# A change to a kernel

A Trainium2 kernel in raw Bass. Each change is traced through the code before it is run; then its result is given, and at the end why.

## The inputs

From the reference program:

~~~python
kernel_name = 'mk_gnn_ffn_d2_gnn_r8_6d3f58'
~~~

The reference program's inputs, by name, type and shape:

~~~text
x: float32 [1250, 512]
src: int32 [41250]
dst: int32 [41250]
edge_attr_512: float32 [41250, 512]
L0_gnn_Wm: float32 [512, 512]
L0_gnn_bm: float32 [512]
L0_gnn_Wu: float32 [512, 1024]
L0_gnn_bu: float32 [512]
L0_gnn_gamma: float32 [512]
L0_gnn_beta: float32 [512]
L0_ffn_router_w: float32 [8, 512]
L0_ffn_w1_all: float32 [8, 256, 512]
L0_ffn_b1_all: float32 [8, 256]
L0_ffn_w2_all: float32 [8, 512, 256]
L0_ffn_b2_all: float32 [8, 512]
L1_gnn_eps: float32 []
L1_gnn_W1: float32 [512, 1024]
L1_gnn_b1: float32 [1024]
L1_gnn_g1: float32 [1024]
L1_gnn_be1: float32 [1024]
L1_gnn_W2: float32 [1024, 512]
L1_gnn_b2: float32 [512]
L1_gnn_g2: float32 [512]
L1_gnn_be2: float32 [512]
L1_ffn_gfc1_w: float32 [512, 512]
L1_ffn_gfc1_b: float32 [512]
L1_ffn_gfc2_w: float32 [8, 512]
L1_ffn_gfc2_b: float32 [8]
L1_ffn_W1: float32 [256, 512]
L1_ffn_b1: float32 [256]
L1_ffn_W2: float32 [512, 256]
L1_ffn_b2: float32 [512]
L1_ffn_ln_g: float32 [512]
L1_ffn_ln_b: float32 [512]
L1_ffn_tv_W1: float32 [8, 256, 512]
L1_ffn_tv_b1: float32 [8, 256]
L1_ffn_tv_W2: float32 [8, 512, 256]
L1_ffn_tv_b2: float32 [8, 512]
L1_ffn_tv_ln_g: float32 [8, 512]
L1_ffn_tv_ln_b: float32 [8, 512]
~~~

## The kernel

This version passes the check below. Parts that the changes do not touch are left out, as marked.

~~~python
from contextlib import ExitStack
import concourse.bass as bass
from concourse import mybir
F32 = mybir.dt.float32
F32R = mybir.dt.float32r
F16 = mybir.dt.float16
BF16 = mybir.dt.bfloat16
I32 = mybir.dt.int32
U32 = mybir.dt.uint32
ALU = mybir.AluOpType
ACT = mybir.ActivationFunctionType
AX = mybir.AxisListType.X
P = 128
NODES, D, EDGES = 1250, 512, 41250
TILES, TP = 10, 125
KT = D // P
GROUP = 4
GROUPS = -(-EDGES // (GROUP * P))
CHUNKS = GROUPS * GROUP
EXPERTS, FF = 8, 256
HID = 1024
EPS = 1e-5
MERGE = 0.03
COLS = [(0, 417), (417, 417), (834, 416)]
NC3 = len(COLS)
BANKS = 8
VEC = {}
_at = 0
for _name, _n in [("bm", 4), ("moe_b1", 16), ("b1", 8), ("g1", 8), ("be1", 8), ("b2", 4), ("g2", 4),
                  ("be2", 4), ("gfc1_b", 4)]:
    VEC[_name] = (_at, _at + _n)
    _at += _n
NVEC = _at
def psum_jobs():
    jobs = [("deg", q) for q in range(3)]
    jobs += [("agg_in", c, f) for c in range(NC3) for f in range(KT)]
    jobs += [("agg", c, o) for c in range(NC3) for o in range(KT)]
    for t in range(TILES + 2):
        if t < TILES:
            jobs.append(("update", t))
        if t >= 2:
            jobs.append(("h1_T", t - 2))
    jobs.append(("router",))
    for e in range(EXPERTS):
        jobs += [("moe_hidden", e, m, c) for m in range(2) for c in range(NC3)]
        jobs += [("moe_out", e, t) for t in range(TILES)]
    jobs += [("gate_T", q) for q in range(3)]
    jobs += [("moe_bias", t) for t in range(TILES)]
    jobs += [("gin", c, f) for c in range(NC3) for f in range(KT)]
    jobs += [("up", h, c) for h in range(8) for c in range(NC3)]
    jobs += [("down", o, c) for o in range(KT) for c in range(NC3)]
    for t in range(TILES + 2):
        if t < TILES:
            jobs.append(("gin_T", t))
        if t >= 2:
            jobs.append(("h3_T", t - 2))
    jobs += [("gate_hidden", o, c) for o in range(KT) for c in range(NC3)]
    jobs += [("gates",)] + [("rows", r) for r in range(3)] + [("b1m",)]
    jobs += [("ffn_hidden", m, c) for m in range(2) for c in range(NC3)]
    jobs += [("ffn_out", t) for t in range(TILES)]
    return {job: n for n, job in enumerate(jobs)}
def norm_calls():
    calls = [("h0", t) for t in range(TILES)]
    for t in range(TILES):
        calls += [("update", t), ("x1", t)]
    calls += [("x2", t) for t in range(TILES)] + [("up", h) for h in range(8)] + [("down", h) for h in range(KT)]
    calls += [("x3", t) for t in range(TILES)] + [("y", t) for t in range(TILES)]
    return {call: n for n, call in enumerate(calls)}
def gnn_ffn_kernel(nc, a, out):
    job_number = psum_jobs()
    norm_number = norm_calls()
    with ExitStack() as ctx:
        def sb(name, shape, dt=F32):
            return ctx.enter_context(nc.sbuf_tensor(name, shape, dt))
        def sem(name):
            return ctx.enter_context(nc.semaphore(name))
        XR = sb("X", [P, TILES * D])
        H = sb("H", [TP, TILES, D])
        HT = sb("HT", [P, KT, NODES])
        AT = sb("AT", [P, TILES * NODES])
        U = sb("U", [P, 8 * NODES])
        W = sb("W", [P, 8192])
        rows = sb("rows", [TP, 3, D])
        hi = sb("hi", [P, GROUP, D], F32R)
        lo = sb("lo", [P, GROUP, D], F32R)
# ... lines 86 to 88 left out
        small = sb("small", [P, 208])
        rng = sb("rng", [2, 16], I32)
        AT3 = AT[0:TP, :].rearrange("p (s n) -> p s n", s=TILES)
        def view(region, at, parts, *shape):
            n = 1
            for s in shape:
                n *= s
            v = region[0:parts, at:at + n]
            if len(shape) == 2:
                return v.rearrange("p (a b) -> p a b", a=shape[0])
            return v
        X = view(XR, 0, TP, TILES, D)
        ZT = view(U, 0, P, KT, NODES)
        UP = KT * NODES
        a_row = view(U, UP, TP, NODES)
# ... lines 104 to 134 left out
        UT = view(U, 0, P, 8, NODES)
        eyeps = view(U, UP + 3900, TP, TP)
        w_msg = view(W, 0, P, KT, D)
        w_upd = view(W, 2048, P, 8, D)
        upd = [view(U, s * D, TP, D) for s in range(2)]
        act_out = [view(U, (2 + s) * D, TP, D) for s in range(2)]
        deg_eye = view(U, UP, TP, TILES, TP)
        moe_w1 = [view(U, UP + s * 1024, P, KT, FF) for s in range(2)]
        moe_w2 = [view(W, s * 1024, P, 2, D) for s in range(2)]
        w1 = view(W, 4096, P, KT, HID)
        w2 = view(W, 0, P, 8, D)
        tv_w1 = view(AT, 0, P, EXPERTS, KT * FF)
        gfc1 = view(AT, 8192, P, KT, D)
        ffn_w1 = view(AT, 10240, P, KT * FF)
        ffn_w2 = view(AT, 11264, P, 2 * D)
        tv_w2 = view(W, 0, P, EXPERTS, 2 * D)
        tv_rows = view(U, UP, EXPERTS + 1, FF + 3 * D)
        gfc2 = view(U, UP + 1800, P, KT, EXPERTS)
        gfc2_b = view(U, UP + 1840, 1, EXPERTS)
        gB9 = view(U, UP + 1900, EXPERTS + 1, 2, TP)
        ghmB = view(U, 4000, P, KT, P)
        ffn_hidden = view(U, 0, P, 2, NODES)
        psum = [ctx.enter_context(nc.psum_tensor(f"psum{b}", [P, 512], F32)) for b in range(BANKS)]
        ln_st = sb("ln_st", [TP, TILES, 6])
        ln_mv = sb("ln_mv", [TP, TILES, 2])
        ln_rs = sb("ln_rs", [TP, TILES])
        ln_ve = sb("ln_ve", [TP, TILES])
        bn_scale = sb("bn_scale", [P, 12])
        bn_shift = sb("bn_shift", [P, 12])
        degp = sb("degp", [TP, 3, TILES])
        deg = sb("deg", [TP, TILES])
        zeros = sb("zeros", [P, D], BF16)
        ch_stats = small[:, 16:34]
        ch_mv = small[:, 34:36]
        ch_rstd = small[:, 36:37]
# ... lines 170 to 177 left out
        pair_b1 = small[:, 74:78]
        eps1 = small[0:TP, 68:69]
        eps_in = small[0:TP, 69:70]
        last_first = small[0:TILES, 70:72]
        lo_n = small[0:TILES, 72:74]
        ones = small[:, 80:208]
        def Q(t):
            return job_number[t]
# ... lines 186 to 202 left out
        a_copied, s_copied, a_T, s_T, aT_copied, sT_copied = (
            [sem(f"{n}{p}") for p in range(2)] for n in ("a_copied", "s_copied", "a_T", "s_T", "aT_copied", "sT_copied"))
# ... lines 205 to 209 left out
        deg_diag = sem("deg_diag")
        var_ready, inv_std_ready = sem("var_ready"), sem("inv_std_ready")
        agg_ready, gelu_in, gelu_done = sem("agg_ready"), sem("gelu_in"), sem("gelu_done")
        h1_ready, pair_b1_set = sem("h1_ready"), sem("pair_b1_set")
        logits_in, exp_done, gate_ready = sem("logits_in"), sem("exp_done"), sem("gate_ready")
        diag_done, xh_done, bias_done = sem("diag_done"), sem("xh_done"), sem("bias_done")
        h2_ready, h3_ready = sem("h2_ready"), sem("h3_ready")
        up_norm, up_done = sem("up_norm"), sem("up_done")
        down_norm, down_done = sem("down_norm"), sem("down_done")
# ... lines 219 to 221 left out
        def slots(eng, n, *rings):
            half = eng.snap((n % 2) * GROUP, min_val=0, max_val=GROUP)
            return [[ring[:, bass.ds(half + j, 1), :].rearrange("p a d -> p (a d)") for j in range(GROUP)]
                    for ring in rings]
# ... lines 226 to 256 left out
        def full(eng, job, loops=0):
            n = Q(job)
            eng.wait_ge(bank_full[n % BANKS], loops + (n // BANKS + 1))
        def emptied(eng, job):
            n = Q(job)
            eng.wait_ge(bank_free[n % BANKS], n // BANKS + 1)
        def bank(job):
            return psum[Q(job) % BANKS]
        def frees(ins, job):
            ins.then_inc(bank_free[Q(job) % BANKS], 1)
        def tile(ap, t):
            return ap[:, :, t * TP:(t + 1) * TP]
        block = ctx.enter_context(nc.Block())
        @block.sync
        def _(sp):
            sp.dma_start(idx, a["edges"]).then_inc(idx_in, 16)
            for t in range(TILES):
                sp.dma_start(H[:, t, :], a["x"][t * TP:(t + 1) * TP, :]).then_inc(x_in, 16)
            sp.dma_start(vec[:, :], a["vec"]).then_inc(vec_in, 16)
            sp.dma_start(eps_in, a["eps"].broadcast_to([TP, 1])).then_inc(vec_in, 16)
            sp.dma_start(router_w[:, :, :], a["router_w"]).then_inc(landed["router_w"], 16)
            sp.dma_start(w_msg, a["w_msg"]).then_inc(wmsg_in, 16)
            for r in range(3):
                sp.dma_start(rows[:, r, :], a["rows"][r:r + 1, :].broadcast_to([TP, D])).then_inc(rows_in, 16)
            def load_tile(groups, t, p, u):
                def group(index, n, which):
                    rows_in_slot, = slots(sp, n, edge_rows)
                    for j in range(GROUP):
                        sp.wait_ge(hi_ready[j], n)
                        sp.wait_ge(lo_ready[j], n)
                        sp.dma_start(rows_in_slot[j],
                                     a["edge_attr"][bass.ds(index * (GROUP * P) + j * P, P), :])\
                          .then_inc(rows_landed[j], 16)
                groups.walk(t, group)
            Groups(sp, load_tile)
            for p in range(2):
                sp.wait_ge(s_T[p], TILES // 2 + 1)
            sp.dma_start(w_upd, a["w_upd"]).then_inc(wupd_in, 16)
            sp.wait_ge(agg_ready, NC3 * KT)
            for t in range(TILES):
                sp.dma_start(X[:, t, :], a["x"][t * TP:(t + 1) * TP, :]).then_inc(x_in, 16)
            full(sp, ("update", TILES - 1))
            for s in range(2):
                sp.dma_start(moe_w1[s], a["moe_w1"][s]).then_inc(moe_in[s], 16)
                sp.dma_start(moe_w2[s], a["moe_w2"][s]).then_inc(moe_in[s], 16)
            sp.dma_start(w1, a["w1"]).then_inc(landed["w1"], 16)
            sp.dma_start(moe_b2, a["moe_b2"]).then_inc(landed["moe_b2"], 16)
            with sp.Fori(0, EXPERTS // 2 - 1) as pair:
                for s in range(2):
                    full(sp, ("moe_out", s, TILES - 1), loops=pair * 4)
                    sp.dma_start(moe_w1[s], a["moe_w1"][bass.ds(pair * 2 + (2 + s), 1), :, :, :].rearrange("e p k f -> p (e k) f"))\
                      .then_inc(moe_in[s], 16)
                    sp.dma_start(moe_w2[s], a["moe_w2"][bass.ds(pair * 2 + (2 + s), 1), :, :, :].rearrange("e p k f -> p (e k) f"))\
                      .then_inc(moe_in[s], 16)
            full(sp, ("moe_out", EXPERTS - 1, TILES - 1))
            sp.dma_start(w2, a["w2"]).then_inc(landed["w2"], 16)
            full(sp, ("gin", NC3 - 1, KT - 1))
            sp.dma_start(gfc1, a["gfc1"]).then_inc(landed["tv_w1"], 16)
            sp.dma_start(tv_w1, a["tv_w1"]).then_inc(landed["tv_w1"], 16)
            sp.dma_start(ffn_w1, a["ffn_w1"]).then_inc(landed["tv_w1"], 16)
            sp.dma_start(ffn_w2, a["ffn_w2"]).then_inc(landed["tv_w1"], 16)
            full(sp, ("down", KT - 1, NC3 - 1))
            sp.dma_start(tv_rows, a["tv_rows"]).then_inc(landed["ffn_small"], 16)
            sp.dma_start(gfc2, a["gfc2"]).then_inc(landed["ffn_small"], 16)
            sp.dma_start(gfc2_b, a["gfc2_b"]).then_inc(landed["ffn_small"], 16)
            sp.dma_start(tv_w2, a["tv_w2"]).then_inc(landed["tv_w2"], 16)
            for t in range(TILES):
                sp.wait_ge(out_ready, t + 1)
                sp.dma_start(out[t * TP:(t + 1) * TP, :], X[:, t, :]).then_inc(stored, 16)
            sp.wait_ge(stored, 16 * TILES)
        @block.gpsimd
        def _(pl):
# ... lines 329 to 343 left out
            def inv_std(name, i):
                pl.wait_ge(var_ready, norm_number[name, i] + 1)
                if name in ("up", "down"):
                    o, v = ch_rstd, ch_ve
                else:
                    o, v = ln_rs[:, i:i + 1], ln_ve[:, i:i + 1]
                pl.tensor_tensor(o, v, minus_half[0:v.shape[0], :], ALU.pow).then_inc(inv_std_ready, 1)
# ... lines 351 to 353 left out
                def group(index, n, which):
                    rows_in_slot, = slots(pl, n, edge_rows)
                    for j in range(0, GROUP, 2):
                        pl.wait_ge(chunk_done[j], n + 1)
                        pl.wait_ge(hi_ready[j], n + 1)
                        pl.tensor_tensor(lo[:, j, :], rows_in_slot[j], hi[:, j, :].bitcast(F32),
                                         ALU.subtract).then_inc(lo_ready[j], 1)
# ... lines 361 to 367 left out
            full(pl, ("update", TILES - 1))
            pl.wait_ge(pool, 3)
            pl.tensor_scalar(eyeps, ident[0:TP, 0:TP], eps1, None, ALU.mult).then_inc(pool, 1)
            pl.wait_ge(pool, 4)
            for t in range(TILES):
                d = AT3[:, t, t * TP:(t + 1) * TP]
                pl.tensor_tensor(d, d, eyeps, ALU.add).then_inc(diag_done, 1)
            for t in range(TILES):
                inv_std("x2", t)
            for t in range(TILES):
                pl.wait_ge(h2_ready, t + 1)
                pl.tensor_tensor(X[:, t, :], X[:, t, :], H[:, t, :], ALU.add).then_inc(xh_done, 1)
            for name, n_out in (("up", 8), ("down", KT), ("x3", TILES)):
                for h in range(n_out):
# ... lines 382 to 392 left out
        def _(ac):
# ... lines 394 to 398 left out
            def copy_counts(q, p, u, t):
                c, w = COLS[q]
                nc.scalar.activation(a_row[:, c:c + w], psum[4 * p + 1 + q][0:TP, 0:w], ACT.Copy,
                                     accum_out=degp[:, q, bass.ds(t, 1)]).then_inc(a_copied[p], 1)
            def copy_counts_T(q, p, u, t):
                s = min(4, TILES - 4 * q)
                nc.scalar.activation(AT3[:, 4 * q:4 * q + s, bass.ds(t * TP, TP)],
                                     psum[4 * p + 1 + q][0:TP, 0:s * TP].rearrange("p (s n) -> p s n", s=s),
                                     ACT.Copy).then_inc(aT_copied[p], 1)
            def split_tile(groups, t, p, u):
                before = not (isinstance(t, int) and t == 0)
                bp, bu = 1 - p, (u if p else u - 1)
                prev = t - 1
                def group(index, n, which):
                    rows_in_slot, hot = slots(ac, n, edge_rows, dst_hot)
                    def first_part(j):
                        ac.wait_ge(rows_landed[j], n * 16)
                        ac.wait_ge(chunk_done[j], n + 1)
                        nc.scalar.activation(hi[:, j, :], rows_in_slot[j], ACT.Copy).then_inc(hi_ready[j], 1)
                    def target(j):
                        ac.wait_ge(hot_ready[j], n + 1)
                        nc.scalar.activation(dst_hot_r[:, j, 0:TP], hot[j][:, 0:TP], ACT.Copy).then_inc(dst_ready[j], 1)
                    def move_previous(j):
                        if before and which == 0:
                            if j == 0:
                                ac.wait_ge(chunk_done[GROUP - 1], n + 1)
                                ac.wait_ge(a_T[p], u)
                            copy_counts(j, bp, bu, prev)
                        if before and which == 1:
                            if j == 0:
                                ac.wait_ge(a_T[bp], bu + 1)
                            copy_counts_T(j, bp, bu, prev)
                    first_part(0)
                    for j in range(GROUP):
                        if j < GROUP - 1:
                            first_part(j + 1)
                        target(j)
                        if j < 3:
                            move_previous(j)
                groups.walk(t, group)
            for j in range(GROUP):
                ac.sem_inc(hi_ready[j], 1)
                ac.sem_inc(dst_ready[j], 1)
            for p in range(2):
                ac.sem_inc(a_copied[p], 3)
                ac.sem_inc(aT_copied[p], 3)
            groups = Groups(ac, split_tile)
            ac.wait_ge(chunk_done[GROUP - 1], ac.snap(groups.done, min_val=1, max_val=GROUPS * TILES) + 1)
            ac.wait_ge(a_T[0], TILES // 2 + 1)
            for q in range(3):
                copy_counts(q, 1, TILES // 2, TILES - 1)
            ac.wait_ge(a_T[1], TILES // 2 + 1)
            for q in range(3):
                copy_counts_T(q, 1, TILES // 2, TILES - 1)
            for q in range(3):
                w = min(4, TILES - 4 * q) * TP
                full(ac, ("deg", q))
                frees(nc.scalar.activation(degB[:, q * 500:q * 500 + w], bank(("deg", q))[:, 0:w], ACT.Copy), ("deg", q))
            for t in range(TILES + 2):
                if t < TILES:
                    emptied(ac, ("update", t))
                    nc.scalar.activation(act_out[t % 2], upd[t % 2], ACT.Gelu).then_inc(gelu_done, 1)
# ... lines 461 to 483 left out
                job = ("gate_T", q)
                full(ac, job)
                frees(nc.scalar.activation(gateT[:, q * 500:q * 500 + w], bank(job)[0:EXPERTS, 0:w], ACT.Copy), job)
            for q, (c, w) in enumerate(COLS):
                for f in range(KT):
                    job = ("gin", q, f)
                    full(ac, job)
                    frees(nc.scalar.activation(HT[:, f, c:c + w], bank(job)[:, 0:w], ACT.Copy), job)
            for name, arr, n_out, normed, finished, off, bvec in (
                    ("up", UT, 8, up_norm, up_done, 0, "b1"), ("down", HT, KT, down_norm, down_done, 8, "b2")):
                b0 = VEC[bvec][0]
# ... lines 495 to 531 left out
        def _(ve):
# ... lines 533 to 536 left out
            def settle():
                ve.wait_ge(dve, steps[0])
            def chain(ins):
                did(ins)
                settle()
            def layer_norm_stats(src, t):
                chain(nc.vector.bn_stats(ln_st[:, t, :], src))
                chain(nc.vector.bn_aggr(ln_mv[:, t, :], ln_st[:, t, :]))
                nc.vector.tensor_scalar(ln_ve[:, t:t + 1], ln_mv[:, t, 1:2], EPS, None, ALU.add).then_inc(var_ready, 1)
            def normalize(dst, src, name, t):
                ve.wait_ge(inv_std_ready, norm_number[name, t] + 1)
                return nc.vector.tensor_scalar(dst, src, ln_mv[:, t, 0:1], ln_rs[:, t:t + 1], ALU.subtract, ALU.mult)
# ... lines 549 to 582 left out
            def copy_sums(p, u):
                nc.vector.tensor_copy(s_row, psum[4 * p][0:TP, :]).then_inc(s_copied[p], 1)
            def copy_sums_T(p, t):
                nc.vector.tensor_copy(ZT[:, :, bass.ds(t * TP, TP)],
                                      psum[4 * p][:, 0:KT * TP].rearrange("p (k n) -> p k n", k=KT)).then_inc(sT_copied[p], 1)
# ... lines 588 to 591 left out
                def group(index, n, which):
                    rows_in_slot, hot, hot_src = slots(ve, n, edge_rows, dst_hot, src_hot)
                    def one_hots(j):
                        ve.wait_ge(chunk_done[j], n)
                        at = index * GROUP + j
                        nc.vector.tensor_scalar(hot_src[j], iota[:, :], src_f[:, bass.ds(at, 1)], None, ALU.is_equal)
                        nc.vector.tensor_scalar(hot[j][:, 0:TP], iota[:, bass.ds(t * TP, TP)],
                                                dst_f[:, bass.ds(at, 1)], None, ALU.is_equal).then_inc(hot_ready[j], 1)
                    def rest_part(j):
                        ve.wait_ge(chunk_done[j], n + 1)
                        ve.wait_ge(hi_ready[j], n + 1)
                        nc.vector.tensor_tensor(lo[:, j, :], rows_in_slot[j], hi[:, j, :].bitcast(F32),
                                                ALU.subtract).then_inc(lo_ready[j], 1)
                    for j in range(3):
                        one_hots(j)
                    rest_part(1)
                    if before and which == 0:
                        ve.wait_ge(chunk_done[GROUP - 1], n + 1)
                        ve.wait_ge(s_T[p], u)
                        copy_sums(bp, bu)
                    if before and which == 1:
                        ve.wait_ge(s_T[bp], bu + 1)
                        copy_sums_T(bp, prev)
                    one_hots(3)
                    rest_part(3)
# ... lines 617 to 624 left out
            groups = Groups(ve, hot_tile)
            ve.wait_ge(chunk_done[GROUP - 1], ve.snap(groups.done, min_val=1, max_val=GROUPS * TILES) + 1)
            ve.wait_ge(s_T[0], TILES // 2 + 1)
            copy_sums(1, TILES // 2)
            ve.wait_ge(s_T[1], TILES // 2 + 1)
            copy_sums_T(1, TILES - 1)
            for p in range(2):
                ve.wait_ge(a_copied[p], 3 * (TILES // 2 + 1))
            chain(nc.vector.tensor_tensor(deg[:, :], degp[:, 0, :], degp[:, 1, :], ALU.add))
            chain(nc.vector.tensor_tensor(deg[:, :], deg[:, :], degp[:, 2, :], ALU.add))
            for p in range(2):
                ve.wait_ge(a_T[p], TILES // 2 + 1)
            nc.vector.tensor_tensor(deg_eye, ident[0:TP, 0:TP].unsqueeze(1).broadcast_to([TP, TILES, TP]),
                                    deg[:, :].unsqueeze(2).broadcast_to([TP, TILES, TP]), ALU.mult).then_inc(deg_diag, 1)
            for q, (c, w) in enumerate(COLS):
                for f in range(KT):
                    job = ("agg_in", q, f)
                    full(ve, job)
                    frees(nc.vector.tensor_tensor(ZT[:, f, c:c + w], bank(job)[:, 0:w], ZT[:, f, c:c + w], ALU.add), job)
            for q in range(3):
                emptied(ve, ("deg", q))
            chain(nc.vector.tensor_scalar(recB, degB, 1.0, None, ALU.max))
            chain(nc.vector.reciprocal(recB, recB))
            chain(nc.vector.tensor_tensor(degB, degB, recB, ALU.mult))
            bm0 = VEC["bm"][0]
            ve.wait_ge(vec_in, 32)
            for q, (c, w) in enumerate(COLS):
                for o in range(KT):
                    job = ("agg", q, o)
# ... lines 654 to 718 left out
            for t in range(TILES + 1):
# ... lines 720 to 724 left out
                    layer_norm_stats(X[:, t, :], t)
                if t >= 1:
                    normalize(H[:, t - 1, :], X[:, t - 1, :], "x2", t - 1).then_inc(h2_ready, 1)
            for name, arr, n_out, normed, off, gv, bv in (("up", UT, 8, up_norm, 0, "g1", "be1"),
                                                          ("down", HT, KT, down_norm, 8, "g2", "be2")):
                for h in range(n_out):
                    for q, (c, w) in enumerate(COLS):
# ... lines 732 to 791 left out
        def _(pe):
            def take(job, loops=0):
                n = Q(job)
                if n >= BANKS:
                    pe.wait_ge(bank_free[n % BANKS], loops + n // BANKS)
                return psum[n % BANKS]
            def fills(ins, job):
                ins.then_inc(bank_full[Q(job) % BANKS], 1)
            def product(job, out_ap, pairs, loops=0):
                take(job, loops)
                for i, (l, r) in enumerate(pairs):
                    mm = nc.tensor.matmul(out_ap, l, r, start=(i == 0), stop=(i == len(pairs) - 1))
                fills(mm, job)
# ... lines 805 to 819 left out
            def turn(p, u):
                pe.wait_ge(a_copied[p], u * 3 + 3)
                for st in range(TILES):
                    mm = nc.tensor.transpose(psum[4 * p + 1 + st // 4][0:TP, (st % 4) * TP:(st % 4 + 1) * TP],
                                             a_row[:, st * TP:(st + 1) * TP], ident[0:TP, 0:TP])
                mm.then_inc(a_T[p], 1)
                pe.wait_ge(s_copied[p], u + 1)
                for f in range(KT):
                    mm = nc.tensor.transpose(psum[4 * p][:, f * TP:(f + 1) * TP], s_row[:, f * P:(f + 1) * P],
                                             ident[0:TP, 0:TP])
                mm.then_inc(s_T[p], 1)
# ... lines 831 to 839 left out
                def group(index, n, which):
                    hot, hot_src = slots(pe, n, dst_hot, src_hot)
                    for j in range(GROUP):
                        pe.wait_ge(hot_ready[j], n + 1)
                        for q, (c, w) in enumerate(COLS):
                            nc.tensor.matmul(psum[4 * p + 1 + q][0:TP, 0:w], hot[j][:, 0:TP], hot_src[j][:, c:c + w],
                                             start=False, stop=False, skip_group_check=True)
                        pe.wait_ge(dst_ready[j], n + 1)
                        nc.tensor.matmul(psum[4 * p][0:TP, :], dst_hot_r[:, j, 0:TP], hi[:, j, :], start=False, stop=False,
                                         skip_group_check=True)
                        pe.wait_ge(lo_ready[j], n + 2)
                        nc.tensor.matmul(psum[4 * p][0:TP, :], dst_hot_r[:, j, 0:TP], lo[:, j, :], start=False, stop=False,
                                         skip_group_check=True).then_inc(chunk_done[j], 1)
# ... lines 853 to 858 left out
                pe.sem_inc(s_T[p], 1)
            Groups(pe, sum_tile)
            turn(1, TILES // 2)
            for p in range(2):
                pe.wait_ge(aT_copied[p], 3 * (TILES // 2 + 1))
                pe.wait_ge(sT_copied[p], TILES // 2 + 1)
            pe.wait_ge(deg_diag, 1)
            for q in range(3):
                job = ("deg", q)
                b = take(job)
                for i in range(min(4, TILES - 4 * q)):
                    mm = nc.tensor.matmul(b[:, i * TP:(i + 1) * TP], ones[0:TP, :], deg_eye[:, 4 * q + i, :], start=True, stop=True)
                fills(mm, job)
            for q, (c, w) in enumerate(COLS):
                for f in range(KT):
                    job = ("agg_in", q, f)
                    product(job, bank(job)[:, 0:w],
                            [(H[:, s, f * P:(f + 1) * P], AT3[:, s, c:c + w]) for s in range(TILES)])
            pe.wait_ge(wmsg_in, 16)
            for q, (c, w) in enumerate(COLS):
                for o in range(KT):
                    if o == 0:
                        for f in range(KT):
                            emptied(pe, ("agg_in", q, f))
                    job = ("agg", q, o)
                    product(job, bank(job)[:, 0:w],
                            [(w_msg[:, k, o * P:(o + 1) * P], ZT[:, k, c:c + w]) for k in range(KT)])
            pe.wait_ge(wupd_in, 16)
            pe.wait_ge(agg_ready, NC3 * KT)
            def transposed(job, t):
                b = take(job)
# ... lines 890 to 938 left out
            for t in range(TILES):
                job = ("moe_bias", t)
                product(job, bank(job)[0:TP, :], [(gateT[:, t * TP:(t + 1) * TP], moe_b2)])
            pe.wait_ge(diag_done, TILES)
            pe.wait_ge(h2_ready, TILES)
            for q, (c, w) in enumerate(COLS):
                for f in range(KT):
                    job = ("gin", q, f)
                    product(job, bank(job)[:, 0:w],
                            [(H[:, s, f * P:(f + 1) * P], AT3[:, s, c:c + w]) for s in range(TILES)])
            pe.wait_ge(landed["w1"], 16)
            for q in range(NC3):
                for f in range(KT):
                    emptied(pe, ("gin", q, f))
            for h in range(8):
                for q, (c, w) in enumerate(COLS):
                    job = ("up", h, q)
# ... lines 956 to 1018 left out
def kernel(**inputs):
# ... lines 1020 to 1023 left out
    def kxm(w):
        return np.ascontiguousarray(w.reshape(-1, P, w.shape[1]).transpose(1, 0, 2))
    pad = GROUPS * GROUP * P - EDGES
    def chunked(i, fill):
        return np.concatenate([i, np.full(pad, fill, np.int32)]).reshape(CHUNKS, P).T
    def cols(v):
        return v.reshape(-1, P).T
# ... lines 1031 to 1054 left out
    aps = {n: nc.dram_tensor(f"in_{n}", v.shape, mybir.dt.from_np(v.dtype), kind="ExternalInput").ap()
           for n, v in f.items()}
    out = nc.dram_tensor("out", (NODES, D), F32, kind="ExternalOutput").ap()
    gnn_ffn_kernel(nc, aps, out)
    r = run_bass_kernel_spmd(nc, [{f"in_{n}": v for n, v in f.items()}], core_ids=[0])
    return r.results[0]["out"]
~~~

## The check

Each version is built for the chip and then run in the instruction-level simulator with its race detector on. The run must end, and the outputs must be finite and agree with the reference within bounds. A version can fail by a data race, a semaphore race, a deadlock, NaN or inf, wrong values, a read of memory that it has not written, or a refusal by the build. The simulator fills memory that was never written with NaN and refuses most reads of bytes that still belong to an earlier tile. The race detector takes semaphore waits and drains, with what follows from them, as order. Queue order serves between TensorE's matmuls and transposes, except in the row-tile case below; on another engine it does not order a compute instruction's write after an earlier compute instruction's read, whatever the distance. It also counts as data races, when nothing orders them, two engines on one PSUM bank and 32-partition quadrant, reads included; two matmuls from different row tiles of one tiling mode into one bank and quadrant; and two Pool instructions in which different Q7 cores both read or both write the same 16 partitions, the cores being counted from each operand's start partition. A wait on an engine's compute instruction covers its earlier compute instructions. Most reads of SBUF or PSUM bytes last written under another tensor's name are refused, padding included.

## Change 1, to the kernel above

~~~diff
--- before.py
+++ after.py
@@ -23,6 +23,8 @@
 MERGE = 0.03
 COLS = [(0, 417), (417, 417), (834, 416)]
 NC3 = len(COLS)
+SPANS = [(0, 500), (500, 500), (1000, 250)]
+F32R_INT = 4096
 BANKS = 8
 VEC = {}
 _at = 0
@@ -32,8 +34,10 @@
     _at += _n
 NVEC = _at
 def psum_jobs():
-    jobs = [("deg", q) for q in range(3)]
-    jobs += [("agg_in", c, f) for c in range(NC3) for f in range(KT)]
+    jobs = [("over",)]
+    jobs += [("agg_in", 0, c, f) for c in range(NC3) for f in range(2)]
+    jobs += [("deg", q) for q in range(3)]
+    jobs += [("agg_in", 1, c, f) for c in range(NC3) for f in range(2)]
     jobs += [("agg", c, o) for c in range(NC3) for o in range(KT)]
     for t in range(TILES + 2):
         if t < TILES:
@@ -46,7 +50,7 @@
         jobs += [("moe_out", e, t) for t in range(TILES)]
     jobs += [("gate_T", q) for q in range(3)]
     jobs += [("moe_bias", t) for t in range(TILES)]
-    jobs += [("gin", c, f) for c in range(NC3) for f in range(KT)]
+    jobs += [("gin", r, c, f) for r in range(2) for c in range(NC3) for f in range(2)]
     jobs += [("up", h, c) for h in range(8) for c in range(NC3)]
     jobs += [("down", o, c) for o in range(KT) for c in range(NC3)]
     for t in range(TILES + 2):
@@ -66,7 +70,7 @@
     calls += [("x2", t) for t in range(TILES)] + [("up", h) for h in range(8)] + [("down", h) for h in range(KT)]
     calls += [("x3", t) for t in range(TILES)] + [("y", t) for t in range(TILES)]
     return {call: n for n, call in enumerate(calls)}
-def gnn_ffn_kernel(nc, a, out):
+def gnn_ffn_kernel(nc, a, out, counts):
     job_number = psum_jobs()
     norm_number = norm_calls()
     with ExitStack() as ctx:
@@ -77,7 +81,9 @@
         XR = sb("X", [P, TILES * D])
         H = sb("H", [TP, TILES, D])
         HT = sb("HT", [P, KT, NODES])
-        AT = sb("AT", [P, TILES * NODES])
+        with nc.sbuf_tensor("AT", [P, TILES * NODES], F32R) as AT:
+            pass
+        late = sb("late", [P, TILES * NODES])
         U = sb("U", [P, 8 * NODES])
         W = sb("W", [P, 8192])
         rows = sb("rows", [TP, 3, D])
@@ -138,15 +144,15 @@
         w_upd = view(W, 2048, P, 8, D)
         upd = [view(U, s * D, TP, D) for s in range(2)]
         act_out = [view(U, (2 + s) * D, TP, D) for s in range(2)]
-        deg_eye = view(U, UP, TP, TILES, TP)
+        deg_eye = view(U, UP + 2500, TP, TILES, TP)
         moe_w1 = [view(U, UP + s * 1024, P, KT, FF) for s in range(2)]
         moe_w2 = [view(W, s * 1024, P, 2, D) for s in range(2)]
         w1 = view(W, 4096, P, KT, HID)
         w2 = view(W, 0, P, 8, D)
-        tv_w1 = view(AT, 0, P, EXPERTS, KT * FF)
-        gfc1 = view(AT, 8192, P, KT, D)
-        ffn_w1 = view(AT, 10240, P, KT * FF)
-        ffn_w2 = view(AT, 11264, P, 2 * D)
+        tv_w1 = view(late, 0, P, EXPERTS, KT * FF)
+        gfc1 = view(late, 8192, P, KT, D)
+        ffn_w1 = view(late, 10240, P, KT * FF)
+        ffn_w2 = view(late, 11264, P, 2 * D)
         tv_w2 = view(W, 0, P, EXPERTS, 2 * D)
         tv_rows = view(U, UP, EXPERTS + 1, FF + 3 * D)
         gfc2 = view(U, UP + 1800, P, KT, EXPERTS)
@@ -154,6 +160,8 @@
         gB9 = view(U, UP + 1900, EXPERTS + 1, 2, TP)
         ghmB = view(U, 4000, P, KT, P)
         ffn_hidden = view(U, 0, P, 2, NODES)
+        hi_half, lo_half = (v[:, :, :].rearrange("p a (b d) -> p (a b) d", b=2) for v in (hi, lo))
+        exact = [[view(XR, 1250 + s * 500, TP, 500) for s in range(2)], [view(U, 2500 + s * 500, TP, 500) for s in range(2)]]
         psum = [ctx.enter_context(nc.psum_tensor(f"psum{b}", [P, 512], F32)) for b in range(BANKS)]
         ln_st = sb("ln_st", [TP, TILES, 6])
         ln_mv = sb("ln_mv", [TP, TILES, 2])
@@ -163,6 +171,7 @@
         bn_shift = sb("bn_shift", [P, 12])
         degp = sb("degp", [TP, 3, TILES])
         deg = sb("deg", [TP, TILES])
+        high_deg = small[0:TP, 0:TILES]
         zeros = sb("zeros", [P, D], BF16)
         ch_stats = small[:, 16:34]
         ch_mv = small[:, 34:36]
@@ -178,6 +187,8 @@
         pair_b1 = small[:, 74:78]
         eps1 = small[0:TP, 68:69]
         eps_in = small[0:TP, 69:70]
+        over_n = small[0:TP, 12:13]
+        over = small[0:1, 13:14].bitcast(I32)
         last_first = small[0:TILES, 70:72]
         lo_n = small[0:TILES, 72:74]
         ones = small[:, 80:208]
@@ -212,7 +223,12 @@
         agg_ready, gelu_in, gelu_done = sem("agg_ready"), sem("gelu_in"), sem("gelu_done")
         h1_ready, pair_b1_set = sem("h1_ready"), sem("pair_b1_set")
         logits_in, exp_done, gate_ready = sem("logits_in"), sem("exp_done"), sem("gate_ready")
-        diag_done, xh_done, bias_done = sem("diag_done"), sem("xh_done"), sem("bias_done")
+        xh_done, bias_done = sem("xh_done"), sem("bias_done")
+        counts_stored = sem("counts_stored")
+        over_in, over_ready = sem("over_in"), sem("over_ready")
+        split_hi, split_lo, split_used = sem("split_hi"), sem("split_lo"), sem("split_used")
+        exact_in = [sem(f"exact_counts_landed{s}") for s in range(2)]
+        exact_used = [sem(f"exact_counts_used{s}") for s in range(2)]
         h2_ready, h3_ready = sem("h2_ready"), sem("h3_ready")
         up_norm, up_done = sem("up_norm"), sem("up_done")
         down_norm, down_done = sem("down_norm"), sem("down_done")
@@ -266,6 +282,19 @@
             ins.then_inc(bank_free[Q(job) % BANKS], 1)
         def tile(ap, t):
             return ap[:, :, t * TP:(t + 1) * TP]
+        def half_slot(eng, layer, k):
+            n = layer * 2 * TILES + k
+            if n >= 2 * GROUP:
+                eng.wait_ge(split_used, n - 2 * GROUP + 1)
+            return n % (2 * GROUP)
+        def exact_blocks():
+            n, loads = 0, 0
+            for layer in range(2):
+                for r in range(2):
+                    for q, (c, w) in enumerate(SPANS):
+                        yield layer, r, q, n, loads
+                        n += TILES // 2
+                        loads += TILES // 2 * (w // TP)
         block = ctx.enter_context(nc.Block())
         @block.sync
         def _(sp):
@@ -292,6 +321,26 @@
             for p in range(2):
                 sp.wait_ge(s_T[p], TILES // 2 + 1)
             sp.dma_start(w_upd, a["w_upd"]).then_inc(wupd_in, 16)
+            sp.wait_ge(counts_stored, 16 * (TILES + 1))
+            over_reg = sp.alloc_register("over")
+            sp.wait_ge(over_ready, 1)
+            sp.reg_load(over_reg, over)
+            def load_exact(layer):
+                with sp.If(sp.snap(over_reg, min_val=0, max_val=NODES) > 0):
+                    for l, r, q, n, loads in exact_blocks():
+                        if l != layer:
+                            continue
+                        c, w = SPANS[q]
+                        with sp.Fori(0, TILES // 2) as i:
+                            froms = [sp.snap((i * 2 + s) * TP) for s in range(2)]
+                            for s in range(2):
+                                sp.wait_ge(exact_used[s], i + (n + 1))
+                                for b in range(w // TP):
+                                    sp.dma_start(exact[layer][s][:, b * TP:(b + 1) * TP],
+                                                 counts[c + b * TP:c + (b + 1) * TP, bass.ds(froms[s], TP)]
+                                                 .rearrange("n s -> s n"),
+                                                 allow_slow_non_contiguous=True).then_inc(exact_in[s], 16)
+            load_exact(0)
             sp.wait_ge(agg_ready, NC3 * KT)
             for t in range(TILES):
                 sp.dma_start(X[:, t, :], a["x"][t * TP:(t + 1) * TP, :]).then_inc(x_in, 16)
@@ -310,7 +359,9 @@
                       .then_inc(moe_in[s], 16)
             full(sp, ("moe_out", EXPERTS - 1, TILES - 1))
             sp.dma_start(w2, a["w2"]).then_inc(landed["w2"], 16)
-            full(sp, ("gin", NC3 - 1, KT - 1))
+            full(sp, ("moe_bias", TILES - 1))
+            load_exact(1)
+            full(sp, ("gin", 1, NC3 - 1, 1))
             sp.dma_start(gfc1, a["gfc1"]).then_inc(landed["tv_w1"], 16)
             sp.dma_start(tv_w1, a["tv_w1"]).then_inc(landed["tv_w1"], 16)
             sp.dma_start(ffn_w1, a["ffn_w1"]).then_inc(landed["tv_w1"], 16)
@@ -368,10 +419,6 @@
             full(pl, ("update", TILES - 1))
             pl.wait_ge(pool, 3)
             pl.tensor_scalar(eyeps, ident[0:TP, 0:TP], eps1, None, ALU.mult).then_inc(pool, 1)
-            pl.wait_ge(pool, 4)
-            for t in range(TILES):
-                d = AT3[:, t, t * TP:(t + 1) * TP]
-                pl.tensor_tensor(d, d, eyeps, ALU.add).then_inc(diag_done, 1)
             for t in range(TILES):
                 inv_std("x2", t)
             for t in range(TILES):
@@ -405,10 +452,19 @@
                 nc.scalar.activation(AT3[:, 4 * q:4 * q + s, bass.ds(t * TP, TP)],
                                      psum[4 * p + 1 + q][0:TP, 0:s * TP].rearrange("p (s n) -> p s n", s=s),
                                      ACT.Copy).then_inc(aT_copied[p], 1)
+            def store_counts(at):
+                ac.dma_start(counts[bass.ds(at, TP), :], a_row).then_inc(counts_stored, 16)
+            def split_half(layer, k):
+                r, s = divmod(k, TILES)
+                at = half_slot(ac, layer, k)
+                nc.scalar.activation(hi_half[0:TP, at, :], H[:, s, r * 256:(r + 1) * 256], ACT.Copy).then_inc(split_hi, 1)
             def split_tile(groups, t, p, u):
                 before = not (isinstance(t, int) and t == 0)
                 bp, bu = 1 - p, (u if p else u - 1)
                 prev = t - 1
+                if before:
+                    prev_at = prev * TP if isinstance(t, int) else ac.snap(prev * TP)
+                    stored_before = t * 16 if isinstance(t, int) else ac.snap(t * 16)
                 def group(index, n, which):
                     rows_in_slot, hot = slots(ac, n, edge_rows, dst_hot)
                     def first_part(j):
@@ -421,12 +477,14 @@
                     def move_previous(j):
                         if before and which == 0:
                             if j == 0:
+                                ac.wait_ge(counts_stored, stored_before)
                                 ac.wait_ge(chunk_done[GROUP - 1], n + 1)
                                 ac.wait_ge(a_T[p], u)
                             copy_counts(j, bp, bu, prev)
                         if before and which == 1:
                             if j == 0:
                                 ac.wait_ge(a_T[bp], bu + 1)
+                                store_counts(prev_at)
                             copy_counts_T(j, bp, bu, prev)
                     first_part(0)
                     for j in range(GROUP):
@@ -439,21 +497,28 @@
             for j in range(GROUP):
                 ac.sem_inc(hi_ready[j], 1)
                 ac.sem_inc(dst_ready[j], 1)
+            ac.sem_inc(counts_stored, 16)
             for p in range(2):
                 ac.sem_inc(a_copied[p], 3)
                 ac.sem_inc(aT_copied[p], 3)
             groups = Groups(ac, split_tile)
             ac.wait_ge(chunk_done[GROUP - 1], ac.snap(groups.done, min_val=1, max_val=GROUPS * TILES) + 1)
             ac.wait_ge(a_T[0], TILES // 2 + 1)
+            ac.wait_ge(counts_stored, 16 * TILES)
             for q in range(3):
                 copy_counts(q, 1, TILES // 2, TILES - 1)
             ac.wait_ge(a_T[1], TILES // 2 + 1)
+            store_counts((TILES - 1) * TP)
             for q in range(3):
                 copy_counts_T(q, 1, TILES // 2, TILES - 1)
+            for k in range(TILES + 5):
+                split_half(0, k)
             for q in range(3):
                 w = min(4, TILES - 4 * q) * TP
                 full(ac, ("deg", q))
                 frees(nc.scalar.activation(degB[:, q * 500:q * 500 + w], bank(("deg", q))[:, 0:w], ACT.Copy), ("deg", q))
+            for k in range(TILES + 5, 2 * TILES):
+                split_half(0, k)
             for t in range(TILES + 2):
                 if t < TILES:
                     emptied(ac, ("update", t))
@@ -484,11 +549,19 @@
                 job = ("gate_T", q)
                 full(ac, job)
                 frees(nc.scalar.activation(gateT[:, q * 500:q * 500 + w], bank(job)[0:EXPERTS, 0:w], ACT.Copy), job)
-            for q, (c, w) in enumerate(COLS):
-                for f in range(KT):
-                    job = ("gin", q, f)
-                    full(ac, job)
-                    frees(nc.scalar.activation(HT[:, f, c:c + w], bank(job)[:, 0:w], ACT.Copy), job)
+            for k in range(TILES + 5):
+                if k < TILES:
+                    ac.wait_ge(h2_ready, k + 1)
+                split_half(1, k)
+            for r in range(2):
+                for q, (c, w) in enumerate(SPANS):
+                    for f in range(2):
+                        job = ("gin", r, q, f)
+                        full(ac, job)
+                        frees(nc.scalar.activation(HT[:, 2 * r + f, c:c + w], bank(job)[:, 0:w], ACT.Copy), job)
+                if r == 0:
+                    for k in range(TILES + 5, 2 * TILES):
+                        split_half(1, k)
             for name, arr, n_out, normed, finished, off, bvec in (
                     ("up", UT, 8, up_norm, up_done, 0, "b1"), ("down", HT, KT, down_norm, down_done, 8, "b2")):
                 b0 = VEC[bvec][0]
@@ -626,21 +699,40 @@
             ve.wait_ge(chunk_done[GROUP - 1], ve.snap(groups.done, min_val=1, max_val=GROUPS * TILES) + 1)
             ve.wait_ge(s_T[0], TILES // 2 + 1)
             copy_sums(1, TILES // 2)
-            ve.wait_ge(s_T[1], TILES // 2 + 1)
-            copy_sums_T(1, TILES - 1)
             for p in range(2):
                 ve.wait_ge(a_copied[p], 3 * (TILES // 2 + 1))
             chain(nc.vector.tensor_tensor(deg[:, :], degp[:, 0, :], degp[:, 1, :], ALU.add))
             chain(nc.vector.tensor_tensor(deg[:, :], deg[:, :], degp[:, 2, :], ALU.add))
+            chain(nc.vector.tensor_scalar(high_deg, deg[:, :], float(F32R_INT), None, ALU.is_gt))
+            nc.vector.tensor_reduce(over_n, high_deg, AX, ALU.add).then_inc(over_in, 1)
+            full(ve, ("over",))
+            nc.vector.tensor_copy(over, bank(("over",))[0:1, 0:1]).then_inc(over_ready, 1)
+            ve.wait_ge(s_T[1], TILES // 2 + 1)
+            copy_sums_T(1, TILES - 1)
+            def split_half(layer, k):
+                r, s = divmod(k, TILES)
+                at = half_slot(ve, layer, k)
+                ve.wait_ge(split_hi, layer * 2 * TILES + k + 1)
+                nc.vector.tensor_tensor(lo_half[0:TP, at, :], H[:, s, r * 256:(r + 1) * 256],
+                                        hi_half[0:TP, at, :].bitcast(F32), ALU.subtract).then_inc(split_lo, 1)
+            for k in range(4):
+                split_half(0, k)
             for p in range(2):
                 ve.wait_ge(a_T[p], TILES // 2 + 1)
             nc.vector.tensor_tensor(deg_eye, ident[0:TP, 0:TP].unsqueeze(1).broadcast_to([TP, TILES, TP]),
                                     deg[:, :].unsqueeze(2).broadcast_to([TP, TILES, TP]), ALU.mult).then_inc(deg_diag, 1)
-            for q, (c, w) in enumerate(COLS):
-                for f in range(KT):
-                    job = ("agg_in", q, f)
-                    full(ve, job)
-                    frees(nc.vector.tensor_tensor(ZT[:, f, c:c + w], bank(job)[:, 0:w], ZT[:, f, c:c + w], ALU.add), job)
+            for k in range(4, TILES + 5):
+                split_half(0, k)
+            for r in range(2):
+                for q, (c, w) in enumerate(SPANS):
+                    for f in range(2):
+                        job = ("agg_in", r, q, f)
+                        z = ZT[:, 2 * r + f, c:c + w]
+                        full(ve, job)
+                        frees(nc.vector.tensor_tensor(z, bank(job)[:, 0:w], z, ALU.add), job)
+                if r == 0:
+                    for k in range(TILES + 5, 2 * TILES):
+                        split_half(0, k)
             for q in range(3):
                 emptied(ve, ("deg", q))
             chain(nc.vector.tensor_scalar(recB, degB, 1.0, None, ALU.max))
@@ -725,6 +817,10 @@
                     layer_norm_stats(X[:, t, :], t)
                 if t >= 1:
                     normalize(H[:, t - 1, :], X[:, t - 1, :], "x2", t - 1).then_inc(h2_ready, 1)
+                if t >= 2:
+                    split_half(1, t - 2)
+            for k in range(TILES - 1, 2 * TILES):
+                split_half(1, k)
             for name, arr, n_out, normed, off, gv, bv in (("up", UT, 8, up_norm, 0, "g1", "be1"),
                                                           ("down", HT, KT, down_norm, 8, "g2", "be2")):
                 for h in range(n_out):
@@ -859,27 +955,70 @@
                 pe.sem_inc(s_T[p], 1)
             Groups(pe, sum_tile)
             turn(1, TILES // 2)
+            pe.wait_ge(sT_copied[0], TILES // 2 + 1)
+            pe.wait_ge(over_in, 1)
+            product(("over",), bank(("over",))[0:1, 0:1], [(over_n, ones[0:TP, 0:1])])
             for p in range(2):
                 pe.wait_ge(aT_copied[p], 3 * (TILES // 2 + 1))
                 pe.wait_ge(sT_copied[p], TILES // 2 + 1)
-            pe.wait_ge(deg_diag, 1)
-            for q in range(3):
-                job = ("deg", q)
-                b = take(job)
-                for i in range(min(4, TILES - 4 * q)):
-                    mm = nc.tensor.matmul(b[:, i * TP:(i + 1) * TP], ones[0:TP, :], deg_eye[:, 4 * q + i, :], start=True, stop=True)
-                fills(mm, job)
-            for q, (c, w) in enumerate(COLS):
-                for f in range(KT):
-                    job = ("agg_in", q, f)
-                    product(job, bank(job)[:, 0:w],
-                            [(H[:, s, f * P:(f + 1) * P], AT3[:, s, c:c + w]) for s in range(TILES)])
+            over_reg = pe.alloc_register("over")
+            pe.wait_ge(over_ready, 1)
+            pe.reg_load(over_reg, over)
+            blocks = {(layer, r, q): (n, loads) for layer, r, q, n, loads in exact_blocks()}
+            for s in range(2):
+                pe.sem_inc(exact_used[s], 1)
+            def counts_product(name, layer, r):
+                many = pe.snap(over_reg, min_val=0, max_val=NODES)
+                with pe.If(many == 0):
+                    for s in range(TILES):
+                        n = (layer * 2 + r) * TILES + s
+                        for part, ready in ((hi_half, split_hi), (lo_half, split_lo)):
+                            pe.wait_ge(ready, n + 1)
+                            for f in range(2):
+                                for q, (c, w) in enumerate(SPANS):
+                                    job = (name, r, q, f)
+                                    opens = s == 0 and part is hi_half
+                                    b = take(job) if opens else bank(job)
+                                    mm = nc.tensor.matmul(b[:, 0:w], part[0:TP, n % (2 * GROUP), f * P:(f + 1) * P],
+                                                          AT3[:, s, c:c + w], start=opens, stop=False, skip_group_check=True)
+                        mm.then_inc(split_used, 1)
+                with pe.If(many > 0):
+                    pe.sem_inc(split_used, TILES)
+                    for q, (c, w) in enumerate(SPANS):
+                        first, loads = blocks[layer, r, q]
+                        for s in range(TILES):
+                            pe.wait_ge(exact_in[s % 2], 16 * (loads + (s // 2 + 1) * (w // TP)))
+                            for f in range(2):
+                                job = (name, r, q, f)
+                                b = take(job) if s == 0 else bank(job)
+                                mm = nc.tensor.matmul(b[:, 0:w], H[:, s, (2 * r + f) * P:(2 * r + f + 1) * P],
+                                                      exact[layer][s % 2][:, 0:w], start=(s == 0), stop=False,
+                                                      skip_group_check=True)
+                            mm.then_inc(exact_used[s % 2], 1)
+            for r in range(2):
+                counts_product("agg_in", 0, r)
+                for q, (c, w) in enumerate(SPANS):
+                    for f in range(2):
+                        job = ("agg_in", r, q, f)
+                        fills(nc.tensor.matmul(bank(job)[:, 0:1], zeros[:, 0:P], zeros[:, 0:1], start=False, stop=True,
+                                               skip_group_check=True), job)
+                if r == 0:
+                    pe.wait_ge(deg_diag, 1)
+                    for q in range(3):
+                        job = ("deg", q)
+                        b = take(job)
+                        for i in range(min(4, TILES - 4 * q)):
+                            mm = nc.tensor.matmul(b[:, i * TP:(i + 1) * TP], ones[0:TP, :], deg_eye[:, 4 * q + i, :],
+                                                  start=True, stop=True)
+                        fills(mm, job)
             pe.wait_ge(wmsg_in, 16)
             for q, (c, w) in enumerate(COLS):
                 for o in range(KT):
-                    if o == 0:
-                        for f in range(KT):
-                            emptied(pe, ("agg_in", q, f))
+                    if q == 0 and o == 0:
+                        for r in range(2):
+                            for c3 in range(NC3):
+                                for f in range(2):
+                                    emptied(pe, ("agg_in", r, c3, f))
                     job = ("agg", q, o)
                     product(job, bank(job)[:, 0:w],
                             [(w_msg[:, k, o * P:(o + 1) * P], ZT[:, k, c:c + w]) for k in range(KT)])
@@ -939,17 +1078,23 @@
             for t in range(TILES):
                 job = ("moe_bias", t)
                 product(job, bank(job)[0:TP, :], [(gateT[:, t * TP:(t + 1) * TP], moe_b2)])
-            pe.wait_ge(diag_done, TILES)
-            pe.wait_ge(h2_ready, TILES)
-            for q, (c, w) in enumerate(COLS):
-                for f in range(KT):
-                    job = ("gin", q, f)
-                    product(job, bank(job)[:, 0:w],
-                            [(H[:, s, f * P:(f + 1) * P], AT3[:, s, c:c + w]) for s in range(TILES)])
+            for r in range(2):
+                counts_product("gin", 1, r)
+                pe.wait_ge(h2_ready, TILES)
+                pe.wait_ge(pool, 4)
+                for q, (c, w) in enumerate(SPANS):
+                    for f in range(2):
+                        job = ("gin", r, q, f)
+                        for i in range(w // TP):
+                            t = c // TP + i
+                            mm = nc.tensor.matmul(bank(job)[:, i * TP:(i + 1) * TP], H[:, t, (2 * r + f) * P:(2 * r + f + 1) * P],
+                                                  eyeps, start=False, stop=(i == w // TP - 1), skip_group_check=True)
+                        fills(mm, job)
             pe.wait_ge(landed["w1"], 16)
-            for q in range(NC3):
-                for f in range(KT):
-                    emptied(pe, ("gin", q, f))
+            for r in range(2):
+                for q in range(NC3):
+                    for f in range(2):
+                        emptied(pe, ("gin", r, q, f))
             for h in range(8):
                 for q, (c, w) in enumerate(COLS):
                     job = ("up", h, q)
@@ -1055,6 +1200,7 @@
     aps = {n: nc.dram_tensor(f"in_{n}", v.shape, mybir.dt.from_np(v.dtype), kind="ExternalInput").ap()
            for n, v in f.items()}
     out = nc.dram_tensor("out", (NODES, D), F32, kind="ExternalOutput").ap()
-    gnn_ffn_kernel(nc, aps, out)
+    counts = nc.dram_tensor("counts", (NODES, NODES), F32, kind="Internal").ap()
+    gnn_ffn_kernel(nc, aps, out, counts)
     r = run_bass_kernel_spmd(nc, [{f"in_{n}": v for n, v in f.items()}], core_ids=[0])
     return r.results[0]["out"]
~~~

### Trace

1. The hunks in order:
- `SPANS` and `F32R_INT` are new constants.
- `psum_jobs`: `("over",)` is placed first. `agg_in` splits into two halves around `deg`, and `gin` gains an index r.
- `AT` becomes F32R and is closed at once. `late` follows with the same size, and `tv_w1`, `gfc1`, `ffn_w1` and `ffn_w2` move to it.
- `deg_eye` moves to UP+2500. New views are `hi_half`, `lo_half`, `exact`, `high_deg`, `over_n` and `over`.
- New semaphores are `counts_stored`, `over_in`, `over_ready`, `split_hi`, `split_lo`, `split_used`, `exact_in` and `exact_used`. `diag_done` is removed.
- SP: a register load of `over`, and conditional exact loads for two layers.
- Pool: the diagonal additions are removed.
- ACT: `counts` stores, halves split to F32R, and new `gin` copies.
- VE: the over count, `lo` halves, and the new `agg_in` order.
- PE: the over product, `counts_product`, closing zero matmuls, `deg` in the middle, and `eyeps` matmuls.
- Host: a DRAM tensor `counts`.

2. `AT` and `late`. Both are [P, 12500] at 4 bytes, and `late` takes the bytes just released. Could a read meet the wrong name? `AT3` is written by `copy_counts_T` and read by PE under AT. The `late` views are filled by SP's DMAs only after `full(sp, ("gin", 1, NC3 - 1, 1))`, which follows the last AT3 matmul. Space does not grow.

3. `counts_stored`. ACT first adds 16. At t=1, `stored_before` is 16, which is met, and the store of tile 0 brings 32. At t=5 the wait is 80 against 16+4*16=80. The last copy waits for 160 = 16+9*16, and SP waits for 176 = 16+10*16. Is `a_row` complete when its DMA starts? The store follows `ac.wait_ge(a_T[bp], bu + 1)`, and PE raised that after `pe.wait_ge(a_copied[p], u * 3 + 3)`. It is complete. The next overwrite waits for the store.

4. Split halves. There are eight slots of 256. On both engines n=8 waits for `split_used` >= 1, n=14 for 7, and n=19 for 12. PE increments once per s, after waiting for `split_hi` and `split_lo` at n+1, so a slot is free of PE and of VE's `hi` read when it is reused. For n<8 the old edge-loop use is closed by both engines' waits on `chunk_done[GROUP - 1]`. Operands are F32R [125,128] by F32R [125,500], and one output row of 500 fp32 fits in 2 KiB.

5. The over chain. VE does `copy_sums(1, 5)`, waits for `a_copied` 18 (3 initial plus 15), forms `deg` and `high_deg`, and reduces with `over_in`. PE finishes `turn(1, 5)`, whose waits were met by ACT's last counts and VE's last sums. It waits for `sT_copied[0]` 6, which is tile 8's copy, so bank 0 is idle. The product then raises `bank_full[0]` to 1. VE passes `full(ve, ("over",))` and executes `nc.vector.tensor_copy(over, bank(("over",))[0:1, 0:1]).then_inc(over_ready, 1)`. PE's and SP's register loads wait for `over_ready`. The numbers meet.
Columns 0 to 13 of `small` may have other names in the unprinted lines. That cannot be settled here.

6. Does that copy return bank 0? The new job numbers are:
- over 0
- agg_in(0) 1 to 6
- deg 7, 8, 9
- agg_in(1) 10 to 15
- agg from 16

`take` for n >= 8 waits for `bank_free[n % BANKS]` to reach n//8. In the printed lines, increments of `bank_free` come from `frees`. The over copy uses `then_inc(over_ready, 1)` and no `frees`, and neither PE's nor SP's handling of `over` adds to `bank_free[0]`.

7. Could an initial increment in an unprinted line cover it? In the old order job 0 is `("deg", 0)`, freed by ACT, and `emptied` for it waits for 0//8+1 = 1. With an initial 1 that wait would hold nothing. `take` also skips its wait for n<8. The protocol therefore starts at zero with one increment per job, and the diff shows no new increment.

8. Run forward with zero high-degree nodes, the likely case for 41250 edges over 1250 nodes. PE enters `many == 0`. At s=0 it takes jobs 1 to 6 without a wait, since n<8. All ten s finish: ACT and VE supply n=0..7 freely, then n=8 and n=9 after `split_used` 1 and 2. The closing zero matmuls fill jobs 1 to 6. `deg_diag` arrives after VE's first four halves. VE needs `a_T` for both parities there, and these were raised by the turns.
In the q loop, deg 0 is job 7 on bank 7 and needs no wait. Deg 1 is job 8 on bank 0: `pe.wait_ge(bank_free[0], 1)`.

9. Who could raise `bank_free[0]` at that moment? Bank 0 holds jobs 0, 8, 16 and so on. Job 0 is never freed. Jobs 8 and 16 are freed only after PE fills them, and PE is stopped in front of 8. ACT copies deg 0, then waits in `full(ac, ("deg", 1))` for `bank_full[0]` >= 2. VE frees jobs 1 to 6, computes halves 10 to 14, and stops in its later halves once ACT's `split_hi` supply ends at 15. SP stands at `agg_ready`. No engine can move.

10. The `many > 0` branch reaches the same `take`, since the deg loop stands outside the If. That branch's early `pe.sem_inc(split_used, TILES)` could let ACT overwrite `hi` halves that VE still reads, but it needs a node above degree 4096.

11. Other places. `deg_eye` at U 7500 to 8750 clears `a_row` at 5000 to 6250, whose last DMA may be in flight, and `eyeps` at 8900. `pe.wait_ge(pool, 4)` replaces `diag_done` and covers `eyeps`. The `gin` order gives matching fills and frees. All of `gin` lies beyond the stop.

12. Weighing: steps 6 to 9 give a stop on every schedule, at the second `deg` job. Nothing traced earlier shows a race or a refusal. The forecast is that PE waits for ever for the bank that the over job never returns, and the run ends in a deadlock.

Verdict before the run: it deadlocks (chance of passing: 3 in 100).

### Result

The version deadlocked.

~~~text
DeadlockException: Deadlock detected!
simulate(): machine quiescent with 54 timeline(s) still parked — deadlock:
  core 0 I-10161: parked on SemWait { wait: SyncWait { sync_type: semaphore, id: 163, ant_name: Some("bank_free0"), wait_mode: sem_ge_imm, wait_value: Some(1), wait_reg: None }, receive_overhead_ns: 29 }
  core 0 I-1366: parked on SemWait { wait: SyncWait { sync_type: semaphore, id: 183, ant_name: Some("agg_ready"), wait_mode: sem_ge_imm, wait_value: Some(12), wait_reg: None }, receive_overhead_ns: 0 }
  core 0 I-2240: parked on SemWait { wait: SyncWait { sync_type: semaphore, id: 181, ant_name: Some("var_ready"), wait_mode: sem_ge_imm, wait_value: Some(11), wait_reg: None }, receive_overhead_ns: 35 }
[cut]
~~~

## Trying a fix

Step 6 found this. I-10161 is PE parked on `bank_free0` >= 1 before `("deg", 1)`, because the `over` copy never frees job 0. I-1366 is SP at `agg_ready` 12. The list is cut. The copy must free the bank; `emptied` can replace `over_ready`.

~~~diff
--- before.py
+++ after.py
@@ -226,5 +226,5 @@
         xh_done, bias_done = sem("xh_done"), sem("bias_done")
         counts_stored = sem("counts_stored")
-        over_in, over_ready = sem("over_in"), sem("over_ready")
+        over_in = sem("over_in")
         split_hi, split_lo, split_used = sem("split_hi"), sem("split_lo"), sem("split_used")
         exact_in = [sem(f"exact_counts_landed{s}") for s in range(2)]
@@ -324,5 +324,5 @@
             sp.wait_ge(counts_stored, 16 * (TILES + 1))
             over_reg = sp.alloc_register("over")
-            sp.wait_ge(over_ready, 1)
+            emptied(sp, ("over",))
             sp.reg_load(over_reg, over)
             def load_exact(layer):
@@ -707,5 +707,5 @@
             nc.vector.tensor_reduce(over_n, high_deg, AX, ALU.add).then_inc(over_in, 1)
             full(ve, ("over",))
-            nc.vector.tensor_copy(over, bank(("over",))[0:1, 0:1]).then_inc(over_ready, 1)
+            frees(nc.vector.tensor_copy(over, bank(("over",))[0:1, 0:1]), ("over",))
             ve.wait_ge(s_T[1], TILES // 2 + 1)
             copy_sums_T(1, TILES - 1)
@@ -963,5 +963,5 @@
                 pe.wait_ge(sT_copied[p], TILES // 2 + 1)
             over_reg = pe.alloc_register("over")
-            pe.wait_ge(over_ready, 1)
+            emptied(pe, ("over",))
             pe.reg_load(over_reg, over)
             blocks = {(layer, r, q): (n, loads) for layer, r, q, n, loads in exact_blocks()}
~~~

Job 0 now gives `bank_free[0]` its first increment, so jobs 8 and 16 meet 1 and 2. Both register loads wait for the same completed copy. The next increment, for `("deg", 1)`, follows PE's wait for 1, so SP's wait should be no semaphore race. The counts of `split_used` and `gin` close on paper. The risk is a later fault in left-out lines, such as overlaps in `small` or U, or the untested `many > 0` branch. A pass is more likely than not. Chance of passing: 77 in 100.

The patched version failed with a data race.

~~~text
RaceCondition: Single-core race (core 0)
WRITE(U) without proper synchronization with prior op READ(U) that updates counts_stored to 176, but this WRITE only waited on counts_stored >= 160. The prior op is SDMA packets on HWDGE queue of Activation (qActDynamicHW) engines 0,1,2,3,4 (#9 on engine 0).
Prior Instruction I-3803 : ACT DMACopy wait:S[a_T1]>=6 out=[dt.float32@counts_set+1406250:[[1250, 125], [1, 1250]]] in=[dt.float32@U_set+5000:[[10000, 125], [1, 1250]]] queue=qActDynamicHW mode=Copy oob_is_err=True cce_op=AluOpType.bypass single_packet=False ant_dge_precooked=True  update:S[counts_stored]+=16
Current Instruction I-6477 : DVE TensorTensor wait:S[bank_full0]>=3 out=[dt.float32@U_set+5000:[[10000, 128], [1, 417]]] in=[dt.float32@psum0_set:[[512, 128], [1, 417]], dt.float32@X_set:[[5120, 128], [1, 417]]] op=AluOpType.mult  update:S[bank_free0]++1
~~~

### A second try, on top of the first

The deadlock is gone, and a race that it hid now shows. Prior I-3803 is ACT's `store_counts((TILES - 1) * TP)`: its DMA reads `a_row` at U+5000 and brings `counts_stored` to 176. Current I-6477 is a DVE multiply of psum0 into U+5000, 417 columns, waiting for `bank_full0` >= 3. Job 16, `("agg", 0, 0)`, fills bank 0 for the third time, so the write likely stands in the left-out part of that loop. DVE knows only 160, through ACT's wait before its last `copy_counts`; 16 + 16*10 = 176 is awaited by SP alone. Waits on `a_T` cover the transposes' read of `a_row`, not the new DMA's, which the change set off. A repair must give DVE the full count before `agg` first writes; one wait ahead of the loop covers its every job, and what follows it through `agg_ready`.

~~~diff
--- before.py
+++ after.py
@@ -740,4 +740,5 @@
             chain(nc.vector.tensor_tensor(degB, degB, recB, ALU.mult))
             bm0 = VEC["bm"][0]
+            ve.wait_ge(counts_stored, 16 * (TILES + 1))
             ve.wait_ge(vec_in, 32)
             for q, (c, w) in enumerate(COLS):
~~~

All ten stores plus the initial 16 make 176, so the wait ends and nothing later raises the count. The stores depend on ACT, on PE's transposes and on the edge loop in front of them, all before `agg`, so no cycle arises. `deg_eye` at U+7500 stays clear of the DMA. Everything past `agg` has not yet been run, so a second clash over U, `hi`, `lo` or `late` in left-out lines could still show. The traced waits there hold, which favours a pass. Chance of passing: 72 in 100.

The patched version passed the check.

The run confirms both mends together in the simulator; the patched version was not run on a chip. The added wait cures the race, since DVE's writes over `a_row` now follow the last counts DMA. It gives up only the chance for `agg` writes to overlap that store. The message names the write itself; its place in the `agg` loop is inferred, because those lines are left out.

## Why change 1 failed

The rule for the deadlock is the code's own: each job in the ring is freed once by its reader. Before the change job 0 was `("deg", 0)`, whose ACT copy went through `frees`, so every later turn of bank 0 was supplied. A chip would hang too, since no increment exists on any schedule, and the Trainium skill's page on debugging hangs lists an unsatisfiable semaphore wait as a cause of hangs.

The runs showed a second fault with another rule. A DMA reads its source after it has been issued, so a compute engine's later write to those bytes must be ordered after its completion, which its completion semaphore shows at the full count. The Trainium skill's page on DMA says that only the full increment tells that a transfer is finished. Before the change only PE's transposes read `a_row`, and VE's waits on `a_T` covered them; `store_counts` added a reader that those waits do not reach. The order is missing on a chip too, whatever the timing of a given run.

The trace in hindsight. The forecast was right. Step 6 decided it, by seeing that the over copy has no `frees`, and steps 8 and 9 followed it to the wait in front of job 8.

Step 9 has one false order: "VE frees jobs 1 to 6, computes halves 10 to 14". The loop `for k in range(4, TILES + 5)` puts halves 4 to 14 before the first `agg_in` addition; the stop at half 15 is unchanged.

Step 7 inferred a zero start from the printed waits, because lines that could raise the semaphore are left out; the parked wait for 1 settles it. Step 12's "Nothing traced earlier shows a race" missed the second fault. Step 3 counted the stores and checked the next overwrite of `a_row` by ACT, and step 11 followed the last store only as far as `deg_eye` and `eyeps`. Neither asked when VE first writes those bytes again, which the second run showed.

The pass closes step 5's doubt about the low columns of `small` only as far as this run reaches. Step 4's claim that a slot is free when it is reused holds only for `many == 0`, as step 10 implies. In the other branch `pe.sem_inc(split_used, TILES)` can come ahead of VE's reads. That fault is still in the patched version.

To carry over. When a job is added to a numbered ring of PSUM banks, check that its reader raises that bank's free semaphore, and follow the next job on the same bank to its wait; a separate ready semaphore does not return the bank. When a DMA is added that reads a buffer, find each later writer of those bytes, under any view, and check that it is ordered after the DMA's read; for a compute write, as here, a wait for the DMA's full count gives that order.
